# A change to a kernel

A Trainium2 kernel in raw Bass. Each change is traced through the code before it is run; then its result is given, and at the end why.

## The inputs

The reference program's inputs, by name, type and shape:

~~~text
L0_attn_x: float32 [8, 1024, 256]
L0_attn_W_kv: float32 [256, 64]
L0_attn_g_kv: float32 [64]
L0_attn_W_kdec: float32 [64, 256]
L0_attn_W_vdec: float32 [64, 256]
L0_attn_W_q: float32 [256, 128]
L0_attn_W_qdec: float32 [128, 256]
L0_attn_W_krope: float32 [256, 512]
L0_attn_W_qrope: float32 [128, 512]
L0_attn_W_o: float32 [256, 256]
L0_ffn_Wm: float32 [256, 256]
L0_ffn_bm: float32 [256]
L0_ffn_expert_emb: float32 [32, 16]
L0_ffn_W1: float32 [16, 32, 128]
L0_ffn_b1: float32 [16, 128]
L0_ffn_W2: float32 [16, 128, 32]
L0_ffn_b2: float32 [16, 32]
L0_ffn_Wo: float32 [256, 256]
L0_ffn_bo: float32 [256]
L0_c: float32 [8, 256]
L0_wmod: float32 [256, 1536]
~~~

## The kernel

This version passes the check below. Parts that the changes do not touch are left out, as marked.

~~~python
from contextlib import ExitStack
import numpy as np
import concourse.bass as bass
from concourse import mybir
F32 = mybir.dt.float32
F32R = mybir.dt.float32r
BF16 = mybir.dt.bfloat16
ALU = mybir.AluOpType
ACT = mybir.ActivationFunctionType
AX = mybir.AxisListType
P = 128
B, T, C = 8, 1024, 256
NT = T // P
CH = C // P
NH, HD, RD = 16, 16, 32
QD = HD + RD
KVR, QR = 64, 128
HG = 4
NG = NH // HG
HP = 64
NP = NH // 2
MROW = QD
VW = 32
SCALE = float(QD) ** -0.5
NEG = -1e38
PTS = 6
FH, FD, NE, FI = 8, 32, 16, 128
XS = 3 * FD + 2
EPS_RMS, EPS_LN = 1e-6, 1e-5
HALF = 512
def rope_tables():
    inv = 1.0 / 10000.0 ** (np.arange(0, RD, 2, dtype=np.float32) / RD)
    f = np.outer(np.arange(T, dtype=np.float32), inv)
    e = np.concatenate([f, f], -1)
    sign = np.where(np.arange(RD) < RD // 2, -1.0, 1.0).astype(np.float32)
    lay = lambda a: np.ascontiguousarray(np.tile(a.T, (HG, 1))).astype(np.float32)
    return lay(np.cos(e)), lay(np.sin(e) * sign)
class Names:
    pass
def build(nc, dram):
    L = Names()
    L.x = dram["x"]
    L.w_kv = dram["w_kv"]
    L.g_kv = dram["g_kv"]
    L.w_kdec = dram["w_kdec"]
    L.w_vdec = dram["w_vdec"]
    L.w_q = dram["w_q"]
    L.w_qdec = dram["w_qdec"]
    L.w_krope = dram["w_krope"]
    L.w_qrope = dram["w_qrope"]
    L.w_o = dram["w_o"]
    L.wm = dram["wm"]
    L.bm = dram["bm"]
    L.emb = dram["emb"]
    L.w1 = dram["w1"]
    L.b1 = dram["b1"]
    L.w2 = dram["w2"]
    L.b2 = dram["b2"]
    L.wo = dram["wo"]
    L.bo = dram["bo"]
    L.cvec = dram["cvec"]
    L.wmod = dram["wmod"]
    L.cos_t = dram["cos_t"]
    L.sin_t = dram["sin_t"]
    L.out = dram["out"]
    root = ExitStack()
    def sb(name, shape, dt=F32, ctx=None):
        return (ctx or root).enter_context(nc.sbuf_tensor(name, shape, dt))
    def sem(name):
        return root.enter_context(nc.semaphore(name))
    with root:
        L.mod_dram = nc.dram_tensor("mod_rows", [B, 6, C], F32, kind="Internal").ap()
        L.gt_dram = nc.dram_tensor("gate_rows", [FH * NE, T], F32, kind="Internal").ap()
        L.ident = sb("ident", [P, P])
        L.identb = sb("identb", [P, P], BF16)
        L.maskb = sb("maskb", [P, P], BF16)
        L.sum4 = sb("sum4", [P, FD])
        L.ones64 = sb("ones64", [KVR, 1])
        L.wqs = sb("wqs", [P, CH, QR])
        L.wkvs = sb("wkvs", [P, CH, KVR])
        L.wkr = sb("wkr", [P, CH, NH * RD])
        L.wqr = sb("wqr", [QR, NH * RD])
        L.wqc = sb("wqc", [QR, NH * HD])
        L.wkvd = sb("wkvd", [KVR, 2, C])
        L.neg1 = sb("neg1", [1, P])
        L.gkv = sb("gkv", [KVR, 1])
        L.wos = sb("wos", [P, CH, C])
        L.wms = sb("wms", [P, CH, C])
        L.wfs = sb("wfs", [P, CH, C])
        L.embd = sb("embd", [P, 4 * NE])
        L.w1s = sb("w1s", [XS, NE, FI], F32R)
        L.w2s = sb("w2s", [P, NE, FD])
        L.b2c = sb("b2c", [P, 4])
        L.bmc = sb("bmc", [P, CH])
        L.bor = sb("bor", [P, C])
        L.cos = sb("cos", [P, T])
        L.sin = sb("sin", [P, T])
        L.rank = sb("rank", [P, NE])
        L.mhalf = sb("mhalf", [P, NT])
        L.xs = sb("xs", [P, NT, C])
        L.gate = sb("gate", [P, 2, C])
        L.moda = sb("moda", [P, 2, CH])
        L.modc = sb("modc", [P, 2, CH])
        L.stat = sb("stat", [P, NT, 6])
        L.mv = sb("mv", [P, NT, 2])
        L.vare = sb("vare", [P, NT])
        L.rstd = sb("rstd", [P, NT])
        L.ao = sb("ao", [P, NT, C])
        L.ps = root.enter_context(nc.psum_tensor("ps", [P, 8, HALF], F32))
        def bank(n, k=1):
            return L.ps[:, n:n + k, :].rearrange("p b c -> p (b c)")
        L.s_w = sem("s_w")
        L.s_wd = sem("s_wd")
        L.s_ws = sem("s_ws")
        L.s_wm = sem("s_wm")
        L.s_c = sem("s_c")
        L.s_pv = sem("s_pv")
        L.s_pp = sem("s_pp")
        L.s_pa = sem("s_pa")
        L.names_a = ["a_x", "a_mod", "a_rstd", "a_tr", "a_ht", "a_lat", "a_latc", "a_qcc", "a_rsc",
                   "a_vac", "a_sq", "a_ss", "a_r", "p_mm", "p_ev", "p_qc", "p_rs", "p_kc", "p_v", "p_sh", "p_rt",
                   "p_add", "p_one", "p_ng", "p_cq0", "p_cq1", "p_ck0", "p_ck1"] + [f"p_mv{g}" for g in range(NG)]
        L.names_c = ["c_s", "c_exp", "c_sel", "c_pv", "c_o", "c_rp", "c_rd", "c_rs", "c_mf",
                     "c_k1"] + [f"c_row{g}" for g in range(NG)]
        L.names_d = ["d_tr", "d_at", "d_o", "d_x1", "d_st", "d_rstd", "d_xn", "d_tr2", "d_h2", "d_t",
                   "d_t32", "d_hi", "d_lo", "d_x2", "d_lg", "d_r", "d_e", "d_gt", "d_gtc", "d_one", "d_w"]
        L.names_e = ["e_l1", "e_gelu", "e_l2", "e_gb0", "e_gb1", "e_gb2", "e_gb3", "e_gy", "e_add", "e_cs", "e_ct", "e_o", "e_x2",
                   "e_out", "e_xb", "e_gd", "e_nx", "e_nm", "e_nst", "e_nr", "e_nn"]
        L.S = {n: sem(n) for n in L.names_a + L.names_c + L.names_d + L.names_e}
        def clear(eng, names):
            for n in names:
                eng.sem_clear(L.S[n])
        L.bank, L.clear = bank, clear
# ... lines 134 to 138 left out
        with nc.Fori(0, B) as L.img:
# ... lines 140 to 154 left out
                L.mx = sb("mx", [P, 2, HG * NT, 2], F32, att)
# ... lines 156 to 160 left out
            with ExitStack() as ffn:
# ... lines 162 to 166 left out
                with ExitStack() as tmp:
                    L.at = sb("at", [P, CH, T], F32, tmp)
# ... lines 169 to 172 left out
                    L.tlo = sb("tlo", [P, CH, T], F32R, tmp)
                    L.lg = sb("lg", [P, NT * FH, NE], F32, tmp)
                    L.ea = sb("ea", [P, NT * FH, NE], F32, tmp)
                    L.eb = sb("eb", [P, NT * FH, NE], F32, tmp)
                    L.ec = sb("ec", [P, NT * FH, NE], F32, tmp)
                    L.gm = sb("gm", [P, 6, NT * FH], F32, tmp)
                    stage_route(nc, L)
# ... lines 180 to 188 left out
def prologue(nc, e):
    with ExitStack() as ctx:
        def sb(name, shape, dt=F32):
            return ctx.enter_context(nc.sbuf_tensor(name, shape, dt))
        w1t = sb("w1t", [XS, NE, FI])
        w1h = sb("w1h", [XS, NE, FI], F32R)
        w1l = sb("w1l", [XS, NE, FI], F32R)
        ct_ = sb("ct_", [P, CH, B])
        cs_ = sb("cs_", [P, CH, B])
# ... lines 198 to 221 left out
        with nc.Block() as block:
            @block.sync
            def _(sp):
                for dst, src in loads:
                    sp.dma_start(dst, src).then_inc(e.s_w, 16)
                sp.wait_ge(e.s_c, 1)
                for k in range(4):
                    sp.dma_start(e.embd[FD * k:FD * k + FD, NE * k:NE * k + NE], e.emb).then_inc(e.s_wd, 16)
                sp.wait_ge(e.s_pv, 2)
                sp.dma_start(e.w1s[0:32, :, :].bitcast(F32), w1h[0:32, :, :].bitcast(F32)).then_inc(e.s_ws, 16)
                sp.dma_start(e.w1s[32:64, :, :].bitcast(F32), w1l[32:64, :, :].bitcast(F32)).then_inc(e.s_ws, 16)
                sp.dma_start(e.w1s[64:97, :, :].bitcast(F32), w1h[64:97, :, :].bitcast(F32)).then_inc(e.s_ws, 16)
                sp.dma_start(e.w1s[97:98, :, :].bitcast(F32), w1l[97:98, :, :].bitcast(F32)).then_inc(e.s_ws, 16)
                sp.wait_ge(e.s_pv, 12)
                sp.dma_start(e.mod_dram.rearrange("b j c -> b (j c)"), mrow[:, :]).then_inc(e.s_wm, 16)
                sp.wait_ge(e.s_w, 16 * len(loads))
                sp.wait_ge(e.s_wd, 64)
                sp.wait_ge(e.s_ws, 64)
                sp.wait_ge(e.s_wm, 16)
            @block.gpsimd
            def _(g):
                g.memset(e.embd[:, :], 0.0).then_inc(e.s_c, 1)
                g.memset(e.ident[:, :], 0.0).then_inc(e.s_c, 1)
                g.memset(e.maskb[:, :], 0.0).then_inc(e.s_c, 1)
                g.memset(e.ones64[:, :], 1.0).then_inc(e.s_c, 1)
                g.memset(e.mhalf[:, :], -0.5).then_inc(e.s_c, 1)
                g.memset(e.neg1[:, :], -1.0).then_inc(e.s_c, 1)
                for k in range(NE):
                    g.memset(e.rank[:, k:k + 1], float(NE - k)).then_inc(e.s_c, 1)
                g.wait_ge(e.s_c, 3)
                g.affine_select(out=e.ident[:, :], in_=e.ident[:, :], compare_op=ALU.not_equal, fill=1.0,
                                base=0, pattern=[[-1, P]], channel_multiplier=1).then_inc(e.s_c, 1)
                g.affine_select(out=e.maskb[:, :], in_=e.maskb[:, :], compare_op=ALU.is_ge, fill=NEG,
                                base=0, pattern=[[-1, P]], channel_multiplier=1).then_inc(e.s_c, 1)
            consts = 6 + NE + 2
            @block.scalar
            def _(act):
                act.wait_ge(e.s_w, 16 * len(loads))
                nc.scalar.activation(cs_[:, :, :], ct_[:, :, :], ACT.Silu).then_inc(e.s_pa, 1)
            @block.tensor
            def _(pe):
                pe.wait_ge(e.s_pa, 1)
                for n in range(3):
                    for k in range(CH):
                        mm = pe.matmul(e.bank(n)[0:B, :], cs_[:, k, :], wmo[:, k, n * HALF:(n + 1) * HALF],
                                       start=(k == 0), stop=(k == CH - 1))
                mm.then_inc(e.s_pp, 1)
            @block.vector
            def _(v):
                v.wait_ge(e.s_w, 16 * len(loads))
                v.tensor_copy(w1h[:, :, :], w1t[:, :, :]).then_inc(e.s_pv, 1)
                v.wait_ge(e.s_pv, 1)
                v.tensor_tensor(w1l[:, :, :], w1t[:, :, :], w1h[:, :, :].bitcast(F32),
                                ALU.subtract).then_inc(e.s_pv, 1)
                v.tensor_scalar(e.wkvd[:, :, :], e.wkvd[:, :, :], e.gkv[:, 0:1], None, ALU.mult).then_inc(e.s_pv, 1)
                v.wait_ge(e.s_c, consts)
                v.tensor_copy(e.identb[:, :], e.ident[:, :]).then_inc(e.s_pv, 1)
                v.tensor_reduce(e.sum4[:, :], e.ident[:, :].rearrange("p (e o) -> p o e", o=FD), AX.X,
                                ALU.add).then_inc(e.s_pv, 1)
                v.wait_ge(e.s_pp, 1)
                m = mrow[:, :].rearrange("b (j c) -> b j c", c=C)
                v.tensor_copy(mrow[:, :], e.bank(0, 3)[0:B, :]).then_inc(e.s_pv, 1)
                v.wait_ge(e.s_pv, 6)
                v.tensor_scalar(m[:, 1::3, :], m[:, 1::3, :], 1.0, None, ALU.add).then_inc(e.s_pv, 1)
                ga = m[:, 2::3, :]
                v.tensor_scalar(g1[:, :, :], ga, -1.0, None, ALU.mult).then_inc(e.s_pv, 1)
                v.wait_ge(e.s_pv, 8)
                v.tensor_tensor(g2[:, :, :], ga, g1[:, :, :], ALU.max).then_inc(e.s_pv, 1)
                v.wait_ge(e.s_pv, 9)
                v.tensor_scalar(g1[:, :, :], ga, 0.0, 2.0, ALU.is_ge, ALU.mult).then_inc(e.s_pv, 1)
                v.tensor_scalar(g2[:, :, :], g2[:, :, :], 0.25, None, ALU.max).then_inc(e.s_pv, 1)
                v.wait_ge(e.s_pv, 11)
                v.scalar_tensor_tensor(out=ga, in0=g1[:, :, :], scalar=-1.0, in1=g2[:, :, :],
                                       op0=ALU.add, op1=ALU.mult).then_inc(e.s_pv, 1)
def load_next(sp, L, n):
    S = L.S
    for c in range(2):
        src = L.x[bass.ds(n, 1)].rearrange("a (t p) c -> p (a t) c", p=P)
        sp.dma_start(L.ao[:, 4 * c:4 * c + 4, :], src[:, 4 * c:4 * c + 4, :]).then_inc(S["e_nx"], 16)
    md = L.mod_dram[bass.ds(n, 1)]
    for j in range(2):
        for h in range(CH):
            sp.dma_start(L.moda[:, j, h:h + 1],
                         md[:, j, h * P:(h + 1) * P].rearrange("a (p o) -> (a p) o", o=1)).then_inc(S["e_nm"], 16)
def norm_stats(v, L):
    S = L.S
    v.wait_ge(S["e_nx"], 32)
    for t in range(NT):
        v.bn_stats(L.stat[:, t, :], L.ao[:, t, :]).then_inc(S["e_nst"], 1)
    for t in range(NT):
        v.wait_ge(S["e_nst"], t + 1)
        v.bn_aggr(L.mv[:, t, :], L.stat[:, t, :]).then_inc(S["e_nst"], 1)
    v.wait_ge(S["e_nst"], 2 * NT)
    v.tensor_scalar(L.vare[:, :], L.mv[:, :, 1], EPS_LN, None, ALU.add).then_inc(S["e_nst"], 1)
def norm_power(g, L):
    S = L.S
    g.wait_ge(S["e_nst"], 2 * NT + 1)
    g.tensor_tensor(L.rstd[:, :], L.vare[:, :], L.mhalf[:, :], ALU.pow).then_inc(S["e_nr"], 1)
def norm_rows(v, L):
    S = L.S
    v.wait_ge(S["e_nr"], 1)
    for t in range(NT):
        v.tensor_scalar(L.ao[:, t, :], L.ao[:, t, :], L.mv[:, t, 0:1], L.rstd[:, t:t + 1],
                        ALU.subtract, ALU.mult).then_inc(S["e_nn"], 1)
def stage_first(nc, L):
    S = L.S
    with nc.Block() as block:
        @block.sync
        def _(sp):
            load_next(sp, L, 0)
            sp.wait_ge(S["e_nm"], 64)
        @block.vector
        def _(v):
            norm_stats(v, L)
            norm_rows(v, L)
        @block.gpsimd
        def _(g):
            norm_power(g, L)
def stage_attend(nc, L):
    bank, S, img = L.bank, L.S, L.img
    steps = [(c, j) for c in range(2) for j in range(4 * c + 4)]
    NS = len(steps)
    LAG = 2
    SLOTS = (NG + 1) * NS + LAG + 4
    PVB, RING = 4, 5
    SWAP = [(i + RD // 2) % RD for i in range(RD)]
    pairs = [(i, n, pr) for i in range(NT) for n in range(i // 4 + 1) for pr in range(2)]
    PER = len(pairs) // NS
    def first_query(c, j):
        return max(0, j - 4 * c) * P
    def key_range(i, n):
        return slice(n * HALF, min((n + 1) * HALF, (i + 1) * P))
    def main_step(s):
        k = s - NS - LAG
        return (k // NS, k % NS) if 0 <= k < NG * NS else None
    def side_parts(s):
        g, n = s // NS, s % NS
        parts = [[], []]
        if g < NG:
            for k in range(PER):
                parts[k * 2 // PER].append(("pair", g, pairs[PER * n + k]))
            if s == 0:
                parts[0] = [("rope", r) for r in range(4, 4 * NG)] + parts[0]
        return parts
    def row_of(s):
        return s // NS - 1 if s % NS == 0 and 1 <= s // NS <= NG else None
    def sums_of(s):
        k = s - NS - LAG
        if k >= 0 and k % NS == 6 and k // NS < NG:
            return k // NS, 0
        if k >= NS and k % NS == 2:
            return k // NS - 1, 1
        return None
    def rope_of(r):
        return r // 4, r // 2 % 2, r % 2
    def uses(items):
        return sum(2 if item[0] == "pair" else 1 for item in items)
    def ring_uses_to_row(group):
        n = 0
        for s in range(SLOTS):
            parts = side_parts(s)
            n += uses(parts[0])
            if row_of(s) is not None:
                n += 1
                if row_of(s) == group:
                    break
            n += (1 if sums_of(s) else 0) + uses(parts[1])
        return n
    diag = [j >= 4 * c for c, j in steps]
    diag_upto = [2 * sum(diag[:n + 1]) for n in range(NS)]
    DIAG = 2 * sum(diag)
    with nc.Block() as block:
        @block.tensor
        def _(pe):
            for c in range(2):
                for j in range(CH):
                    for t in range(4 * c, 4 * c + 4):
                        mm = pe.transpose(bank(CH * c + j)[:, (t % 4) * P:(t % 4 + 1) * P],
                                          L.xn[:, t, j * P:(j + 1) * P], L.ident[:, :])
                    mm.then_inc(S["a_tr"], 1)
            for c in range(2):
                pe.wait_ge(S["a_ht"], 2 * c + 2)
# ... lines 404 to 408 left out
            def rope(r, out):
                g, isk, c = rope_of(r)
                tk = slice(c * HALF, (c + 1) * HALF)
                hd = slice(g * HG * RD, (g + 1) * HG * RD)
                if isk:
                    for k in range(CH):
                        mm = pe.matmul(out, L.wkr[:, k, hd], L.ht[:, k, tk], start=(k == 0), stop=(k == CH - 1))
                else:
                    mm = pe.matmul(out, L.wqr[:, hd], L.qct[:, tk], start=True, stop=True)
                return mm
            for c in range(2):
# ... lines 420 to 422 left out
            for t in range(NT):
                mm = pe.matmul(bank(0)[:, t:t + 1], L.kvsq[:, t * P:(t + 1) * P], L.ones64[:, :],
                               start=True, stop=True)
            mm.then_inc(S["a_ss"], 1)
            for c in range(2):
                rope(2 + c, bank(4 + c)).then_inc(S["p_mm"], 1)
            pe.wait_ge(S["a_r"], 1)
            for half, b in ((0, 6), (1, 0)):
                for c in range(2):
                    mm = pe.matmul(bank(b + c), L.wqc[:, half * P:(half + 1) * P],
                                   L.qct[:, c * HALF:(c + 1) * HALF], start=True, stop=True)
                mm.then_inc(S["p_qc"], 1)
            pe.wait_ge(S["a_rstd"], 1)
            pe.wait_ge(S["p_ev"], 2)
            for t in range(NT):
                mm = pe.matmul(bank(2 + t // 4)[:, (t % 4) * P:(t % 4 + 1) * P],
                               L.rstd[:, t:t + 1].broadcast_to([P, P]), L.ident[:, :], start=True, stop=True)
            mm.then_inc(S["p_rs"], 1)
            for half, b in ((0, 4), (1, 6)):
                if half == 0:
                    pe.wait_ge(S["p_ev"], 4)
                else:
                    pe.wait_ge(S["a_qcc"], 1)
                for c in range(2):
                    mm = pe.matmul(bank(b + c), L.wkvd[:, 0, half * P:(half + 1) * P],
                                   L.kvt[:, c * HALF:(c + 1) * HALF], start=True, stop=True)
                mm.then_inc(S["p_kc"], 1)
            for half, b in ((0, 0), (1, 2)):
                if half == 0:
                    pe.wait_ge(S["a_qcc"], 2)
                else:
                    pe.wait_ge(S["a_rsc"], 1)
                for t in range(4):
                    tok = slice((4 * half + t) * P, (4 * half + t + 1) * P)
                    mm = pe.matmul(bank(b + t // 2)[:, t % 2 * C:(t % 2 + 1) * C], L.kvt[:, tok], L.wkvd[:, 1, :],
                                   start=True, stop=True)
                mm.then_inc(S["p_v"], 1)
            used = [0]
            def ring():
                r = used[0]
                used[0] += 1
                if r >= 3:
                    pe.wait_ge(S["c_rd"], r - 2)
                return bank(RING + r % 3)
            def scores(g, n, pr):
                c, j = steps[n]
                f = first_query(c, j)
                u = 2 * (NS * g + n) + pr
                if n == 0 and pr == 0:
                    pe.wait_ge(S[f"c_row{g}"], 32)
                    if g == 0:
                        pe.wait_ge(S["a_vac"], 2)
                if u >= 2:
                    pe.wait_ge(S["c_exp"], u - 1)
                for hh in range(2):
                    rows = slice(HP * hh, HP * hh + MROW + 1)
                    mm = pe.matmul(bank(2 * (u % 2) + hh)[:, 0:HALF - f],
                                   L.k2[rows, 2 * g + pr, j * P:(j + 1) * P].bitcast(F32),
                                   L.q2[rows, 2 * g + pr, c * HALF + f:(c + 1) * HALF].bitcast(F32),
                                   start=True, stop=True)
                mm.then_inc(S["c_s"], 1)
            def values(g, n):
                c, j = steps[n]
                f = first_query(c, j)
                N = NS * g + n
                pe.wait_ge(S["c_exp"], 2 * (N + 1))
                pe.wait_ge(S["c_sel"], DIAG * g + diag_upto[n])
                if j == 0 and 2 * g + c:
                    pe.wait_ge(S["c_o"], 2 * g + c)
                for h in range(HG):
                    u = 2 * N + h // 2
                    mm = pe.matmul(bank(PVB)[h * VW:(h + 1) * VW, f:HALF], L.va[:, j, HG * g + h, :],
                                   L.pt[:, u % PTS, h % 2, f:HALF], start=(j == 0), stop=(j == 4 * c + 3))
                mm.then_inc(S["c_pv"], 1)
            def pair(g, i, n, pr):
                keys = key_range(i, n)
                w = keys.stop - keys.start
                diagonal = n == i // 4
                outs = [ring(), ring()]
                for hh in range(2):
                    rows = slice(HP * hh, HP * hh + QD)
                    mm = pe.matmul(outs[hh][:, 0:w], L.q2[rows, 2 * g + pr, i * P:(i + 1) * P],
                                   L.k2[rows, 2 * g + pr, keys], start=True, stop=not diagonal)
                    if not diagonal:
                        mm.then_inc(S["c_rp"], 1)
                if diagonal:
                    for out in outs:
                        pe.matmul(out[:, w - P:w], L.identb[:, :], L.maskb[:, :], start=False,
                                  stop=True).then_inc(S["c_rp"], 1)
            def side(items):
                for item in items:
                    if item[0] == "pair":
                        pair(item[1], *item[2])
                    else:
                        rope(item[1], ring()).then_inc(S["c_rp"], 1)
            def turn_row(g):
                out = ring()
                pe.wait_ge(S["c_mf"], g + 1)
                pe.transpose(out[0:HG * NT, 0:P], L.mxf[:, g % 2, :], L.ident[:, :]).then_inc(S["c_rp"], 1)
            def turn_sums(g, c):
                out = ring()
                pe.wait_ge(S["c_o"], 2 * g + c + 1)
                for t in range(4):
                    mm = pe.transpose(out[:, t * P:(t + 1) * P], L.ot[:, c, t * P:(t + 1) * P], L.ident[:, :])
                mm.then_inc(S["c_rp"], 1)
            for s in range(SLOTS):
                parts = side_parts(s)
                now, before = main_step(s), main_step(s - 1)
                if s == 0:
                    pe.wait_ge(S["p_ev"], 6)
                    side(parts[0][:4 * NG - 4])
                    parts[0] = parts[0][4 * NG - 4:]
                if s < NG * NS and s % NS == 0:
                    pe.wait_ge(S[f"p_mv{s // NS}"], 16 * 2 * HG)
                    if s == 0:
                        pe.wait_ge(S["p_cq0"], 16 * HG)
                        pe.wait_ge(S["p_ck0"], 16 * HG)
                    if s == NS:
                        pe.wait_ge(S["p_cq1"], 16 * (NH - HG))
                        pe.wait_ge(S["p_ck1"], 16 * (NH - HG))
                if now:
                    scores(*now, 0)
                side(parts[0])
                if row_of(s) is not None:
                    turn_row(row_of(s))
                if now:
                    scores(*now, 1)
                if sums_of(s):
                    turn_sums(*sums_of(s))
                if before:
                    values(*before)
                side(parts[1])
                if s < NS + LAG:
                    for _ in range(3):
                        pe.matmul(bank(PVB), L.identb[:, :], L.identb[:, :].unsqueeze(1).broadcast_to([P, 4, P]),
                                  start=True, stop=True)
        @block.vector
        def _(v):
            for c in range(2):
                for j in range(CH):
                    n = CH * c + j
                    v.wait_ge(S["a_tr"], n + 1)
                    v.tensor_scalar(L.ht[:, j, c * HALF:(c + 1) * HALF], bank(n), L.moda[:, 1, j:j + 1],
                                    L.moda[:, 0, j:j + 1], ALU.mult, ALU.add).then_inc(S["a_ht"], 1)
            for c in range(2):
                v.wait_ge(S["a_lat"], 2 * c + 1)
                v.tensor_copy(L.qct[:, c * HALF:(c + 1) * HALF], bank(6 + c)).then_inc(S["a_latc"], 1)
            def rope(r, src, freed):
                c = rope_of(r)[2]
                tk = slice(c * HALF, (c + 1) * HALF)
                if r >= 3:
                    v.wait_ge(S["p_add"], r - 2)
# ... lines 575 to 584 left out
                            ALU.add).then_inc(S["a_r"], 1)
            for c in range(2):
                v.wait_ge(S["p_mm"], 2 + c + 1)
                rope(2 + c, bank(4 + c), S["p_ev"])
            for half, b in ((0, 4), (1, 6)):
                v.wait_ge(S["p_kc"], half + 1)
                v.wait_ge(S["a_rsc"], 1)
                v.tensor_tensor(L.ck[:, half, :], bank(b, 2), L.rsb[:, :], ALU.mult).then_inc(S["p_ev"], 1)
            used = [0]
            def ring():
                used[0] += 1
                v.wait_ge(S["c_rp"], used[0])
                return bank(RING + (used[0] - 1) % 3)
            def largest(g, i, n, pr):
                keys = key_range(i, n)
                for hh in range(2):
                    out = ring()
                    v.tensor_reduce(L.mx[:, g % 2, (2 * hh + pr) * NT + i, n:n + 1], out[:, 0:keys.stop - keys.start],
                                    AX.X, ALU.max).then_inc(S["c_rd"], 1)
            def side(items):
                for item in items:
                    if item[0] == "pair":
                        largest(item[1], *item[2])
                    else:
                        rope(item[1], ring(), S["c_rd"])
            def fold_row(g):
                v.wait_ge(S["c_rd"], used[0])
                v.tensor_reduce(L.mxf[:, g % 2, :], L.mx[:, g % 2, :, :], AX.X, ALU.max).then_inc(S["c_mf"], 1)
            def copy_row(g):
                out = ring()
                if g >= 2:
                    v.wait_ge(S[f"c_row{g - 2}"], 32)
                v.tensor_copy(L.mr[:, g % 2, :], out[0:HG * NT, 0:P]).then_inc(S["c_rd"], 1)
            def normalise(g, c):
                src = ring().rearrange("p (t h w) -> p t h w", t=4, w=VW)
                m = 2 * g + c
                if m == 0:
                    v.wait_ge(S["p_cq0"], 16 * HG)
                    v.wait_ge(S["p_cq1"], 16 * (NH - HG))
                v.reciprocal(L.rs[:, c, :, :], src[:, :, :, HD]).then_inc(S["c_rs"], 1)
                v.wait_ge(S["c_rs"], m + 1)
                dst = L.ao[:, 4 * c:4 * c + 4, g * HG * HD:(g + 1) * HG * HD]
                v.tensor_tensor(dst.rearrange("p t (h d) -> p t h d", d=HD), src[:, :, :, 0:HD],
                                L.rs[:, c, :, :].unsqueeze(3).broadcast_to([P, 4, HG, HD]),
                                ALU.mult).then_inc(S["c_rd"], 1)
            v.memset(L.mx[:, :, :, 1:2], NEG).then_inc(S["c_k1"], 1)
            v.wait_ge(S["c_k1"], 1)
            for s in range(SLOTS):
                parts = side_parts(s)
                side(parts[0])
                if row_of(s) is not None:
                    copy_row(row_of(s))
                if sums_of(s):
                    normalise(*sums_of(s))
                side(parts[1])
                if s < NG * NS and s % NS == NS - 1:
                    fold_row(s // NS)
        @block.scalar
        def _(act):
            for c in range(2):
                act.wait_ge(S["a_lat"], 2 * c + 2)
                nc.scalar.copy(L.kvt[:, c * HALF:(c + 1) * HALF], bank(4 + c)[0:KVR, :]).then_inc(S["a_sq"], 1)
                nc.scalar.activation(L.kvsq[:, c * HALF:(c + 1) * HALF], bank(4 + c)[0:KVR, :],
                                     ACT.Square).then_inc(S["a_sq"], 1)
            for half, b in ((0, 6), (1, 0)):
                act.wait_ge(S["p_qc"], half + 1)
                nc.scalar.copy(L.cq[:, half, :], bank(b, 2)).then_inc(S["a_qcc"], 1)
                if half == 0:
                    act.wait_ge(S["a_qcc"], 1)
                    for h in range(HG):
                        base = HP * (h % 2) + RD
                        act.dma_start(L.q2[base:base + HD, h // 2, :].bitcast(F32),
                                      L.cq[HD * h:HD * h + HD, 0, :]).then_inc(S["p_cq0"], 16)
            act.wait_ge(S["p_rs"], 1)
            nc.scalar.copy(L.rsb[:, :], bank(2, 2)).then_inc(S["a_rsc"], 1)
            act.wait_ge(S["a_rstd"], 1)
            for half, b in ((0, 0), (1, 2)):
                act.wait_ge(S["p_v"], half + 1)
                for t in range(4):
                    tile = 4 * half + t
                    src = bank(b, 2)[:, t * C:(t + 1) * C].rearrange("p (h d) -> p h d", d=HD)
                    ins = nc.scalar.activation(L.va[:, tile, :, 0:HD], src, ACT.Copy, scale=L.rstd[:, tile:tile + 1])
                ins.then_inc(S["a_vac"], 1)
            def weights(g, n, pr):
                c, j = steps[n]
                f = first_query(c, j)
                N = NS * g + n
                u = 2 * N + pr
                act.wait_ge(S["c_s"], u + 1)
                if N >= 3:
                    act.wait_ge(S["c_pv"], N - 2)
                nc.scalar.activation(L.pt[:, u % PTS, :, f:HALF], L.ps[:, 2 * (u % 2):2 * (u % 2) + 2, 0:HALF - f],
                                     ACT.Exp, scale=SCALE).then_inc(S["c_exp"], 1)
            def outputs(g, c):
                m = 2 * g + c
                act.wait_ge(S["c_pv"], NS * g + (4 if c == 0 else NS))
                if m >= 2:
                    act.wait_ge(S["c_rs"], m - 1)
                nc.scalar.copy(L.ot[:, c, :], bank(PVB)).then_inc(S["c_o"], 1)
            for s in range(SLOTS):
                now = main_step(s)
                k = s - NS - LAG
                if now:
                    weights(*now, 0)
                    weights(*now, 1)
                if k >= 0 and k % NS == 4 and k // NS < NG:
                    outputs(k // NS, 0)
                if k >= NS and k % NS == 0:
                    outputs(k // NS - 1, 1)
        @block.gpsimd
        def _(g):
            L.clear(g, L.names_e)
            g.memset(L.va[:, :, :, HD:HD + 1], 1.0).then_inc(S["p_one"], 1)
            g.memset(L.va[:, :, :, HD + 1:VW], 0.0).then_inc(S["p_one"], 1)
            def add(r):
                gr, isk, c = rope_of(r)
                g.wait_ge(S["p_rt"], r + 1)
                if gr:
                    g.wait_ge(S[f"p_mv{gr - 1}"], 16 * 2 * HG)
                g.tensor_tensor(L.rc[:, isk, c * HALF:(c + 1) * HALF], L.rt[:, r % 3, 0, :],
                                L.rt[:, r % 3, 1, :], ALU.add).then_inc(S["p_add"], 1)
            for r in range(2):
                add(r)
            g.wait_ge(S["a_r"], 1)
            g.tensor_tensor(L.rstd[:, :], L.vare[:, :], L.mhalf[:, :], ALU.pow).then_inc(S["a_rstd"], 1)
            for r in range(2, 4):
                add(r)
            def select(gr, n):
                c, j = steps[n]
                f = first_query(c, j)
                for pr in range(2):
                    u = 2 * (NS * gr + n) + pr
                    g.wait_ge(S["c_exp"], u + 1)
                    blk = L.pt[:, u % PTS, :, f:f + P]
                    g.affine_select(out=blk, in_=blk, compare_op=ALU.is_ge, fill=0.0, base=0,
                                    pattern=[[0, 2], [1, P]], channel_multiplier=-1).then_inc(S["c_sel"], 1)
            for s in range(SLOTS):
                now = main_step(s)
                for part in side_parts(s):
                    for item in part:
                        if item[0] == "rope":
                            add(item[1])
                if now and diag[now[1]]:
                    select(*now)
        @block.sync
        def _(sp):
            def move_rope(g, k):
                dst = (L.q2, L.k2)[k]
                sp.wait_ge(S["p_add"], 4 * g + 2 * k + 2)
                for h in range(HG):
                    base = HP * (h % 2)
                    sp.dma_start(dst[base:base + RD, 2 * g + h // 2, :].bitcast(F32),
                                 L.rc[RD * h:RD * h + RD, k, :]).then_inc(S[f"p_mv{g}"], 16)
            def move_content(k, heads, done):
                dst, src = (L.q2, L.k2)[k], (L.cq, L.ck)[k]
                for head in heads:
                    base, h = HP * (head % 2) + RD, head % 8
                    sp.dma_start(dst[base:base + HD, head // 2, :].bitcast(F32),
                                 src[HD * h:HD * h + HD, head // 8, :]).then_inc(done, 16)
            def move_row(g):
                sp.wait_ge(S["c_rd"], ring_uses_to_row(g))
                for hh in range(2):
                    sp.dma_start(L.q2[HP * hh + MROW:HP * hh + MROW + 1, 2 * g:2 * g + 2, :].bitcast(F32),
                                 L.mr[2 * NT * hh:2 * NT * hh + 2 * NT, g % 2, :]).then_inc(S[f"c_row{g}"], 16)
            move_rope(0, 0)
            move_rope(0, 1)
            sp.wait_ge(S["p_ev"], 5)
            move_content(1, range(HG), S["p_ck0"])
            sp.wait_ge(S["a_qcc"], 2)
            move_content(0, range(HG, NH), S["p_cq1"])
            for g in range(1, NG):
                move_rope(g, 0)
                move_rope(g, 1)
            sp.wait_ge(S["p_ev"], 6)
            move_content(1, range(HG, NH), S["p_ck1"])
            for hh in range(2):
                sp.dma_start(L.k2[HP * hh + MROW:HP * hh + MROW + 1, :, :].bitcast(F32)
                             .rearrange("o h (t p) -> o (h t) p", p=P),
                             L.neg1[:, :].unsqueeze(1).broadcast_to([1, NP * NT, P])).then_inc(S["p_ng"], 16)
            for c in range(2):
                src = L.x[bass.ds(img, 1)].rearrange("a (t p) c -> p (a t) c", p=P)
                sp.dma_start(L.xs[:, 4 * c:4 * c + 4, :], src[:, 4 * c:4 * c + 4, :]).then_inc(S["a_x"], 16)
            md = L.mod_dram[bass.ds(img, 1)]
            for k, j in enumerate((3, 4)):
                for h in range(CH):
                    sp.dma_start(L.modc[:, k, h:h + 1],
                                 md[:, j, h * P:(h + 1) * P].rearrange("a (p o) -> (a p) o", o=1)
                                 ).then_inc(S["a_mod"], 16)
            for k, j in enumerate((2, 5)):
                sp.dma_start(L.gate[:, k, :], md[:, j, :].broadcast_to([P, C])).then_inc(S["a_mod"], 16)
            sp.wait_ge(S["p_ng"], 32)
            for g in range(NG):
                move_row(g)
            for g in range(NG):
                sp.wait_ge(S[f"c_row{g}"], 32)
            sp.wait_ge(S["a_x"], 32)
            sp.wait_ge(S["a_mod"], 96)
            sp.wait_ge(S["p_one"], 2)
def stage_route(nc, L):
    S, bank = L.S, L.bank
    G = NT * FH
    with nc.Block() as block:
        @block.tensor
        def _(pe):
            for c in range(2):
                for j in range(CH):
                    for t in range(4 * c, 4 * c + 4):
                        mm = pe.transpose(bank(CH * c + j)[:, (t % 4) * P:(t % 4 + 1) * P],
                                          L.ao[:, t, j * P:(j + 1) * P], L.ident[:, :])
                    mm.then_inc(S["d_tr"], 1)
            pe.wait_ge(S["d_w"], 5)
            for t in range(NT):
                pe.wait_ge(S["d_at"], 2 * (t // 4) + 2)
                if t >= 4:
                    pe.wait_ge(S["d_x1"], t - 3)
                for k in range(CH):
                    mm = pe.matmul(bank(4 + t % 4)[:, 0:C], L.at[:, k, t * P:(t + 1) * P], L.wog[:, k, :],
                                   start=(k == 0), stop=(k == CH - 1))
                mm.then_inc(S["d_o"], 1)
            for c in range(2):
                for j in range(CH):
                    for t in range(4 * c, 4 * c + 4):
                        pe.wait_ge(S["d_xn"], t + 1)
                        mm = pe.transpose(bank(CH * c + j)[:, (t % 4) * P:(t % 4 + 1) * P],
                                          L.xn2[:, t, j * P:(j + 1) * P], L.ident[:, :])
                    mm.then_inc(S["d_tr2"], 1)
            for c in range(2):
                pe.wait_ge(S["d_h2"], 2 * c + 2)
                for j in range(CH):
                    for k in range(CH):
                        mm = pe.matmul(bank(4 + 2 * c + j), L.wms[:, k, j * P:(j + 1) * P],
                                       L.h2t[:, k, c * HALF:(c + 1) * HALF], start=(k == 0), stop=(k == CH - 1))
                    mm.then_inc(S["d_t"], 1)
            for t in range(NT):
                pe.wait_ge(S["d_t32"], 2 * (t // 4) + 2)
                for j in range(CH):
                    o = (t % 4) * P + j * 4 * NE
                    mm = pe.matmul(bank(t // 4)[:, o:o + 4 * NE], L.t32[:, j, t * P:(t + 1) * P], L.embd[:, :],
                                   start=True, stop=True)
            mm.then_inc(S["d_lg"], 1)
            pe.wait_ge(S["d_r"], 17)
            for t in range(NT):
                mm = pe.transpose(bank(2 + t // 4)[:, (t % 4) * P:(t % 4 + 1) * P],
                                  L.eb[:, t * FH:(t + 1) * FH, :].rearrange("p a b -> p (a b)"), L.ident[:, :])
            mm.then_inc(S["d_gt"], 1)
        @block.vector
        def _(v):
# ... lines 832 to 863 left out
            def step(ins):
                done[0] += 1
                ins.then_inc(S["d_r"], 1)
                v.wait_ge(S["d_r"], done[0])
            def wide(a):
                return a.unsqueeze(2).broadcast_to([P, G, NE])
# ... lines 870 to 896 left out
        def _(act):
            for n in range(4):
                c, j = n // 2, n % 2
                act.wait_ge(S["d_tr"], n + 1)
                nc.scalar.copy(L.at[:, j, c * HALF:(c + 1) * HALF], bank(n)).then_inc(S["d_at"], 1)
            for n in range(4):
                c, j = n // 2, n % 2
                act.wait_ge(S["d_t"], n + 1)
                tk = slice(c * HALF, (c + 1) * HALF)
                nc.scalar.activation(L.t32[:, j, tk], bank(4 + n), ACT.Identity,
                                     bias=L.bmc[:, j:j + 1]).then_inc(S["d_t32"], 1)
                act.wait_ge(S["d_t32"], n + 1)
                nc.scalar.copy(L.thi[:, j, tk], L.t32[:, j, tk]).then_inc(S["d_hi"], 1)
            act.wait_ge(S["d_r"], 3)
            nc.scalar.activation(L.ec[:, :, :], L.ec[:, :, :], ACT.Exp).then_inc(S["d_e"], 1)
        @block.gpsimd
        def _(g):
            L.clear(g, L.names_a)
            L.clear(g, L.names_c)
            g.memset(L.x2[3 * FD:XS, :, :].bitcast(F32), 1.0).then_inc(S["d_one"], 1)
            g.wait_ge(S["d_one"], 1)
            g.wait_ge(S["d_st"], 2 * NT + 1)
            g.tensor_tensor(L.rstd[:, :], L.vare[:, :], L.mhalf[:, :], ALU.pow).then_inc(S["d_rstd"], 1)
        @block.sync
        def _(sp):
            for n in range(4):
                c, j = n // 2, n % 2
                tk = slice(c * HALF, (c + 1) * HALF)
                sp.wait_ge(S["d_hi"], n + 1)
                sp.wait_ge(S["d_lo"], n + 1)
                for h in range(4):
                    rows = slice(FD * h, FD * h + FD)
                    for k, src in enumerate((L.thi, L.thi, L.tlo)):
                        sp.dma_start(L.x2[FD * k:FD * k + FD, 4 * j + h, tk].bitcast(F32),
                                     src[rows, j, tk].bitcast(F32)).then_inc(S["d_x2"], 16)
            sp.wait_ge(S["d_x2"], 16 * 48)
def stage_experts(nc, L):
    S, bank = L.S, L.bank
    EG = NE // 4
    NQ = FH * EG
    HM, GB, AC = 8, 4, 5
    EARLY = 18
    with nc.Block() as block:
        @block.tensor
        def _(pe):
            def inner(u):
                h, e = u // NE, u % NE
                if u >= 3:
                    pe.wait_ge(S["e_gelu"], u - 2)
                for c in range(2):
                    mm = pe.matmul(bank(2 * (u % 3) + c), L.w1s[:, e, :], L.x2[:, h, c * HALF:(c + 1) * HALF],
                                   start=True, stop=True)
                mm.then_inc(S["e_l1"], 1)
            def outer(q, c):
                eg = q % EG
                pe.wait_ge(S["e_gelu"], 4 * (q + 1))
                if q:
                    pe.wait_ge(S["e_gy"], 2 * q + c - 1)
                if q == EARLY + 1:
                    pe.wait_ge(S["e_ct"], c + 1)
                for k in range(4):
                    mm = pe.matmul(bank(6 + c)[FD * k:FD * k + FD, :], L.w2s[:, 4 * eg + k, :],
                                   L.hm[:, (4 * q + k) % HM, c * HALF:(c + 1) * HALF], start=True, stop=True)
                mm.then_inc(S["e_l2"], 1)
            def combine(j, q):
                pe.wait_ge(S["e_add"], 12 * (j + 1))
                pe.wait_ge(S["e_gy"], 2 * q + 2)
                for c in range(2):
                    for h in range(4):
                        mm = pe.matmul(bank(6 + c)[FD * h:FD * h + FD, :], L.sum4[:, :],
                                       L.acc[:, (4 * j + h) % AC, c * HALF:(c + 1) * HALF], start=True, stop=True)
                    mm.then_inc(S["e_cs"], 1)
            for u in range(4 * NQ + 5):
                if u < 4 * NQ:
                    inner(u)
                if u >= 6 and u % 4 == 2:
                    outer(u // 4 - 1, 0)
                if u >= 8 and u % 4 == 0:
                    outer(u // 4 - 2, 1)
                    if u // 4 - 2 == EARLY:
                        combine(0, EARLY)
                if u == 4 * NQ:
                    outer(NQ - 1, 0)
                    outer(NQ - 1, 1)
                    break
            combine(1, NQ - 1)
            pe.wait_ge(S["e_ct"], 4)
            for t in range(NT):
                if t >= 6:
                    pe.wait_ge(S["e_x2"], t - 5)
                for k in range(CH):
                    mm = pe.matmul(bank(t % 6)[:, 0:C], L.ct[:, k, t * P:(t + 1) * P], L.wfg[:, k, :],
                                   start=(k == 0), stop=(k == CH - 1))
                mm.then_inc(S["e_o"], 1)
        @block.scalar
        def _(act):
            for u in range(4 * NQ):
                act.wait_ge(S["e_l1"], u + 1)
                if u >= HM:
                    act.wait_ge(S["e_l2"], 2 * (u // 4) - 2)
                nc.scalar.activation(L.hm[:, u % HM, :], bank(2 * (u % 3), 2), ACT.Gelu).then_inc(S["e_gelu"], 1)
        @block.sync
        def _(sp):
            sp.dma_start(L.gt_dram, L.gt[:, :]).then_inc(S["e_gd"], 16)
            sp.wait_ge(S["e_gd"], 16)
            for q in range(NQ):
                if q >= GB:
                    sp.wait_ge(S["e_gy"], 2 * (q - GB) + 2)
                if q == GB:
                    load_next(sp, L, (L.img + 1) & (B - 1))
                for k in range(4):
                    sp.dma_start(L.gb[FD * k:FD * k + FD, q % GB, :],
                                 L.gt_dram[4 * q + k:4 * q + k + 1, :].broadcast_to([FD, T])
                                 ).then_inc(S[f"e_gb{q % GB}"], 16)
            for c in range(2):
                sp.wait_ge(S["e_x2"], 4 * c + 4)
                dst = L.out[bass.ds(L.img, 1)].rearrange("a (t p) c -> p (a t) c", p=P)
                sp.dma_start(dst[:, 4 * c:4 * c + 4, :], L.ob[:, 4 * c:4 * c + 4, :]).then_inc(S["e_out"], 16)
            sp.wait_ge(S["e_out"], 32)
            sp.wait_ge(S["e_nm"], 64)
        @block.vector
        def _(v):
            def gated(q, c):
                h, eg = q // EG, q % EG
                v.wait_ge(S["e_l2"], 2 * q + c + 1)
                if c == 0:
                    v.wait_ge(S[f"e_gb{q % GB}"], 64 * (q // GB + 1))
                tk = slice(c * HALF, (c + 1) * HALF)
                if eg == 0:
                    if h >= AC and c == 0:
                        v.wait_ge(S["e_cs"], 2)
                    dst = L.acc[:, h % AC, tk]
                else:
                    if h and c == 0:
                        v.wait_ge(S["e_add"], 3 * h + eg - 3)
                    dst = L.gy[:, eg - 1, tk]
                v.scalar_tensor_tensor(out=dst, in0=bank(6 + c), scalar=L.b2c[:, eg:eg + 1],
                                       in1=L.gb[:, q % GB, tk], op0=ALU.add, op1=ALU.mult).then_inc(S["e_gy"], 1)
            def gathered(j):
                for c in range(2):
                    v.wait_ge(S["e_cs"], 2 * j + c + 1)
                    v.tensor_copy(L.ct[:, j, c * HALF:(c + 1) * HALF], bank(6 + c)).then_inc(S["e_ct"], 1)
            for q in range(NQ):
                gated(q, 0)
                gated(q, 1)
                if q == 12:
                    norm_stats(v, L)
                if q == 16:
                    norm_rows(v, L)
                if q == EARLY:
                    gathered(0)
            gathered(1)
            v.wait_ge(S["e_xb"], 1)
            for t in range(NT):
                v.wait_ge(S["e_o"], t + 1)
                v.tensor_tensor(L.ob[:, t, :], bank(t % 6)[:, 0:C], L.xs[:, t, :], ALU.add).then_inc(S["e_x2"], 1)
        @block.gpsimd
        def _(g):
            L.clear(g, L.names_d)
            g.tensor_tensor(L.xs[:, :, :], L.xs[:, :, :], L.bog[:, :].unsqueeze(1).broadcast_to([P, NT, C]),
                            ALU.add).then_inc(S["e_xb"], 1)
            for h in range(FH):
                for eg in range(1, EG):
                    q = EG * h + eg
                    if q == 13:
                        norm_power(g, L)
                    g.wait_ge(S["e_gy"], 2 * q + 2)
                    if eg > 1:
                        g.wait_ge(S["e_add"], 3 * h + eg - 1)
                    g.tensor_tensor(L.acc[:, h % AC, :], L.acc[:, h % AC, :], L.gy[:, eg - 1, :],
                                    ALU.add).then_inc(S["e_add"], 1)
_INS = {
# ... lines 1069 to 1075 left out
def kernel(**inputs):
# ... lines 1077 to 1081 left out
    for name, a in [(k, np.ascontiguousarray(inputs[n])) for k, n in _INS.items()] + [("cos_t", cos), ("sin_t", sin)]:
        arrays[f"in_{name}"] = a
        dram[name] = nc.dram_tensor(f"in_{name}", a.shape, mybir.dt.from_np(a.dtype), kind="ExternalInput").ap()
    dram["out"] = nc.dram_tensor("out", (B, T, C), F32, kind="ExternalOutput").ap()
# ... lines 1086 to 1090 left out
~~~

## The check

Each version is built for the chip and then run in the instruction-level simulator with its race detector on. The run must end, and the outputs must be finite and agree with the reference within bounds. A version can fail by a data race, a semaphore race, a deadlock, NaN or inf, wrong values, a read of memory that it has not written, or a refusal by the build. The simulator fills memory that was never written with NaN and refuses most reads of bytes that still belong to an earlier tile.

## Change 1, to the kernel above

~~~diff
--- before.py
+++ after.py
@@ -73,7 +73,8 @@
         L.gt_dram = nc.dram_tensor("gate_rows", [FH * NE, T], F32, kind="Internal").ap()
         L.ident = sb("ident", [P, P])
         L.identb = sb("identb", [P, P], BF16)
-        L.maskb = sb("maskb", [P, P], BF16)
+        L.mka = sb("mka", [P, 2, HP, 2], BF16)
+        L.mkb = sb("mkb", [P, 2, HP, 2], BF16)
         L.sum4 = sb("sum4", [P, FD])
         L.ones64 = sb("ones64", [KVR, 1])
         L.wqs = sb("wqs", [P, CH, QR])
@@ -242,18 +243,27 @@
             def _(g):
                 g.memset(e.embd[:, :], 0.0).then_inc(e.s_c, 1)
                 g.memset(e.ident[:, :], 0.0).then_inc(e.s_c, 1)
-                g.memset(e.maskb[:, :], 0.0).then_inc(e.s_c, 1)
+                g.memset(e.mka[:, :, :, :], 0.0).then_inc(e.s_c, 1)
                 g.memset(e.ones64[:, :], 1.0).then_inc(e.s_c, 1)
                 g.memset(e.mhalf[:, :], -0.5).then_inc(e.s_c, 1)
                 g.memset(e.neg1[:, :], -1.0).then_inc(e.s_c, 1)
                 for k in range(NE):
                     g.memset(e.rank[:, k:k + 1], float(NE - k)).then_inc(e.s_c, 1)
-                g.wait_ge(e.s_c, 3)
+                g.memset(e.mkb[:, :, :, :], 0.0).then_inc(e.s_c, 1)
+                g.wait_ge(e.s_c, 7 + NE)
                 g.affine_select(out=e.ident[:, :], in_=e.ident[:, :], compare_op=ALU.not_equal, fill=1.0,
                                 base=0, pattern=[[-1, P]], channel_multiplier=1).then_inc(e.s_c, 1)
-                g.affine_select(out=e.maskb[:, :], in_=e.maskb[:, :], compare_op=ALU.is_ge, fill=NEG,
-                                base=0, pattern=[[-1, P]], channel_multiplier=1).then_inc(e.s_c, 1)
-            consts = 6 + NE + 2
+                for h in range(2):
+                    g.wait_ge(e.s_c, 8 + NE + 4 * h)
+                    rows = slice(HP * h, HP * h + HP)
+                    for out, cmp, fill, pattern in (
+                            (e.mka[rows, 0, :, :], ALU.not_equal, 1.0, [[-1, HP], [0, 2]]),
+                            (e.mka[rows, 1, :, 0], ALU.not_equal, 1.0, [[-1, HP]]),
+                            (e.mkb[rows, 0, :, :], ALU.is_ge, NEG, [[-1, HP], [0, 2]]),
+                            (e.mkb[rows, 1, :, 1], ALU.not_equal, NEG, [[-1, HP]])):
+                        g.affine_select(out=out, in_=out, compare_op=cmp, fill=fill,
+                                        base=0, pattern=pattern, channel_multiplier=1).then_inc(e.s_c, 1)
+            consts = 7 + NE + 1 + 8
             @block.scalar
             def _(act):
                 act.wait_ge(e.s_w, 16 * len(loads))
@@ -344,6 +354,7 @@
     LAG = 2
     SLOTS = (NG + 1) * NS + LAG + 4
     PVB, RING = 4, 5
+    FILL = 6
     SWAP = [(i + RD // 2) % RD for i in range(RD)]
     pairs = [(i, n, pr) for i in range(NT) for n in range(i // 4 + 1) for pr in range(2)]
     PER = len(pairs) // NS
@@ -380,12 +391,12 @@
         n = 0
         for s in range(SLOTS):
             parts = side_parts(s)
-            n += uses(parts[0])
+            n += uses(parts[0]) + uses(parts[1])
             if row_of(s) is not None:
                 n += 1
                 if row_of(s) == group:
                     break
-            n += (1 if sums_of(s) else 0) + uses(parts[1])
+            n += 1 if sums_of(s) else 0
         return n
     diag = [j >= 4 * c for c, j in steps]
     diag_upto = [2 * sum(diag[:n + 1]) for n in range(NS)]
@@ -506,9 +517,14 @@
                     if not diagonal:
                         mm.then_inc(S["c_rp"], 1)
                 if diagonal:
-                    for out in outs:
-                        pe.matmul(out[:, w - P:w], L.identb[:, :], L.maskb[:, :], start=False,
-                                  stop=True).then_inc(S["c_rp"], 1)
+                    for part in range(2):
+                        for hh, out in enumerate(outs):
+                            rows = slice(HP * hh, HP * hh + HP)
+                            mm = pe.matmul(out[:, w - P:w], L.mka[rows, part, :, :].rearrange("p a b -> p (a b)"),
+                                           L.mkb[rows, part, :, :].rearrange("p a b -> p (a b)"),
+                                           start=False, stop=part == 1)
+                            if part == 1:
+                                mm.then_inc(S["c_rp"], 1)
             def side(items):
                 for item in items:
                     if item[0] == "pair":
@@ -543,17 +559,17 @@
                 if now:
                     scores(*now, 0)
                 side(parts[0])
+                if now:
+                    scores(*now, 1)
+                side(parts[1])
                 if row_of(s) is not None:
                     turn_row(row_of(s))
-                if now:
-                    scores(*now, 1)
                 if sums_of(s):
                     turn_sums(*sums_of(s))
                 if before:
                     values(*before)
-                side(parts[1])
                 if s < NS + LAG:
-                    for _ in range(3):
+                    for _ in range(FILL):
                         pe.matmul(bank(PVB), L.identb[:, :], L.identb[:, :].unsqueeze(1).broadcast_to([P, 4, P]),
                                   start=True, stop=True)
         @block.vector
@@ -597,9 +613,10 @@
                 return bank(RING + (used[0] - 1) % 3)
             def largest(g, i, n, pr):
                 keys = key_range(i, n)
+                w = keys.stop - keys.start
                 for hh in range(2):
                     out = ring()
-                    v.tensor_reduce(L.mx[:, g % 2, (2 * hh + pr) * NT + i, n:n + 1], out[:, 0:keys.stop - keys.start],
+                    v.tensor_reduce(L.mx[:, g % 2, (2 * hh + pr) * NT + i, n:n + 1], out[:, 0:w],
                                     AX.X, ALU.max).then_inc(S["c_rd"], 1)
             def side(items):
                 for item in items:
@@ -631,12 +648,15 @@
             v.wait_ge(S["c_k1"], 1)
             for s in range(SLOTS):
                 parts = side_parts(s)
+                if s == 0:
+                    side(parts[0][:4 * NG - 4])
+                    parts[0] = parts[0][4 * NG - 4:]
                 side(parts[0])
+                side(parts[1])
                 if row_of(s) is not None:
                     copy_row(row_of(s))
                 if sums_of(s):
                     normalise(*sums_of(s))
-                side(parts[1])
                 if s < NG * NS and s % NS == NS - 1:
                     fold_row(s // NS)
         @block.scalar
~~~

### Trace

1. The hunks, in order.
 - build: `maskb` [128,128] bf16 becomes `mka` and `mkb`, each [128,2,64,2] bf16.
 - prologue, Pool: two memsets, a new wait, eight selects on half-partition slices, `consts`; semaphore `s_c`.
 - stage_attend: `FILL = 6`.
 - `ring_uses_to_row`: `parts[1]` counted before the row; feeds `move_row` waits on `c_rd`.
 - `pair`: one K=128 mask matmul per bank becomes two K=64 matmuls per bank; ring banks 5 to 7, `c_rp`.
 - PE loop: `scores(*now, 1)` and `side(parts[1])` move ahead of `turn_row`, `turn_sums` and `values`; 6 filler matmuls into bank 4.
 - `largest`: local `w`, same slice.
 - DVE loop: `parts[1]` moves ahead of `copy_row` and `normalise`; s = 0 splits `parts[0]`.
 build, prologue and rope are partly left out; every printed use of `maskb` is replaced.

2. Counts of `s_c`. Memsets: embd, ident, mka, ones64, mhalf, neg1 give 6; rank gives 16, total 22; mkb makes 23. `g.wait_ge(e.s_c, 7 + NE)` waits 23, so all zeros are in place. The ident select makes 24. For h=0 the wait is 8+16+0 = 24, met; four selects give 28. For h=1 the wait is 8+16+4 = 28, met; four more give 32. `consts = 7 + NE + 1 + 8` is 32. Vector waits for exactly the total, and SP's `wait_ge(e.s_c, 1)` still follows the embd memset, the first on Pool. No count is short or unreachable.

3. Do the four unspaced selects in one half touch each other's bytes? Per partition, part 0 of `mka` is bytes 0 to 255 and part 1 bytes 256 to 511; `mkb` is another tensor. The in-place reads cover only the select's own slice, whose zeros were waited for at 23. Halves 0:64 and 64:128 are different partitions, with a wait between. PE reads come in a later block, and the Vector wait on 32 puts all Pool writes before the prologue's end. Closed. Shapes: [64,64,2] against `[[-1, HP], [0, 2]]`, and [64,64] against `[[-1, HP]]`; they agree.

4. Is the mask the same matrix? With r the row within the half, part 0 of `mka` is 1 where r = q//2, for both q of a pair. Part 0 of `mkb` keeps 0 where r − a ≥ 0, so it holds NEG where k//2 > r. Product: NEG where k//2 > q//2. Part 1: `mka[..., 0]` gives 1 at q = 2r; `mkb[..., 1]` gives NEG at k = 2r+1. Product: NEG at even q, k = q+1. Examples: q=4,k=5 comes from part 1; q=5,k=4 gets none; q=5,k=6 comes from part 0; q=127 gets none. The union is exactly k > q, without overlap, so no sum reaches −2e38.

5. Does `channel_multiplier` count from the slice's first partition at rows 64:128? The printed code assumes so; the older selects all start at partition 0, and the Trainium skill does not say. If it counted absolutely, for h=1 p is 64 to 127 and a at most 63: the `not_equal` tests would all keep 0, so the mask of hh=1 would be zero. What would follow? `largest` would then take a maximum over future keys too. That value is only a shift subtracted through row `MROW`, it cancels in `normalise` through the ones column, and `select` zeroes future weights anyway. A larger finite shift changes results only through underflow. So even the bad reading need not break the output.

6. New matmul operands. `mka[rows, part]` flattens to [64,128] with contiguous columns, `mkb` likewise: K=64, M=128, N=128 in bf16, starting at partition 0 or 64. Output goes to `out[:, w-P:w]`, inside one bank. The Trainium skill allows row tiles at 0/32/64/96 and warns that two row tiles writing one bank at the same time collide. Do they? For hh=0, the score matmul uses rows 0:48 and the masks rows 0:64, all to `outs[0]`; for hh=1 rows 64:112 and 64:128, all to `outs[1]`. The two outs are consecutive ring uses, hence different banks. Reuse by another tile is separated by `c_rd`. Closed by `rows = slice(HP * hh, HP * hh + HP)` paired with `outs[hh]`.

7. Accumulation. The start=True score sets columns 0:w on all four quadrants, then both masks add with start=False. The interleaving hh0, hh1, hh0, hh1 never issues a second start in either bank. `c_rp` rises only at part 1, once per bank, in bank order: 2 per pair, matching Vector's two `ring()` calls. The skill states that matmuls complete in program order, so the part 1 increment covers part 0.

8. Ring order. PE per slot: parts[0], parts[1], row, sums. Vector: parts[0], parts[1], `copy_row`, `normalise`. Both agree. At s = 0 both run 12 ropes, then the pair; splitting changes nothing on Vector. PER = 24//12 = 2, so 4 uses a slot. Row 0: slots 0 to 11 use 12+48 = 60, slot 12 adds 4, the row is use 65; `ring_uses_to_row(0)` returns 65. Row 1: slots 13 to 23 add 44, sums at s=20 add 1, slot 24 adds 4, the row is 115, and the function agrees. The row is the last counted use, so `move_row` reads `mr` after its copy.

9. Can the new order deadlock? At s=12, PE runs parts of group 1 before `turn_row(0)`. Those need `c_rd` of older uses only; Vector does `fold_row(0)` at the end of s=11 from uses already issued, then consumes the parts, then `copy_row`. `turn_row(0)` waits `c_mf` 1, already produced. `scores(0,0)` at s=14 waits `c_row0`, issued after s=12. At s=20 `turn_sums(0,0)` waits `c_o` 1: ACT needs `c_pv` 4, and values n=0..4 were issued by s=19. At s=28 `turn_sums(0,1)` needs `c_pv` 12; values n=11 was issued at s=26. `scores(N,1)` ahead of `values(N-1)` waits `c_exp` 2N, that is ACT's step N−1, which needs values N−4. Closed; last row at s=48 and last sums at s=64 lie below SLOTS = 66.

10. Filler. Six matmuls into bank 4 in slots 0 to 13. Bank 4's earlier reader is Vector's `ck` product, covered by `pe.wait_ge(S["p_ev"], 6)`. First `values` is at s=15 with start=True. Nobody reads filler. Closed. `identb` is still written in the prologue. SBUF grows by 1024 − 256 = 768 bytes per partition; the total cannot be formed.

11. Weighing. No count, order or bank rule is broken. The riskiest new access is the pair of half-array mask matmuls, closed by each row half having its own ring bank and by part 1 carrying the increment. Residual doubt: partition numbering of the half selects, which the softmax shift tolerates, and the small space growth. The forecast is a pass.

Verdict before the run: it passes the check (chance of passing: 91 in 100).

### Result

The version passed the check. It also gave the right result on a Trainium2 chip.

## Why change 1 passed

A near version failed with a data race:

~~~text
RaceCondition: Serialization hazard (Pool instruction with Q7 core 4 reading SBUF partitions 64-79 then Pool instruction with Q7 core 0 reading SBUF partitions 64-79): the earlier instruction is Pool instruction #29 and engine Pool is only synchronized with Pool instructions through #27 when the current instruction issues; two Q7 cores both reading, or both writing, the same 16 SBUF partitions at the same time can corrupt data and hang the Pool engine (seen on trn2 hardware). Make the Pool engine wait for the earlier instruction's completion before it issues the current one.
Earlier instruction:
[cut]
~~~

From that version to this one:

~~~diff
--- before.py
+++ after.py
@@ -254,6 +254,6 @@
                 g.affine_select(out=e.ident[:, :], in_=e.ident[:, :], compare_op=ALU.not_equal, fill=1.0,
                                 base=0, pattern=[[-1, P]], channel_multiplier=1).then_inc(e.s_c, 1)
-                done = 8 + NE
                 for h in range(2):
+                    g.wait_ge(e.s_c, 8 + NE + 4 * h)
                     rows = slice(HP * h, HP * h + HP)
                     for out, cmp, fill, pattern in (
~~~

The easiest place to break is the Pool engine's move from selects that start at partition 0 to selects on `rows = slice(HP * h, HP * h + HP)`. Q7 cores count from an operand's start partition. In the `ident` select (start 0) core 4 serves partitions 64-79. In an h = 1 select (start 64) core 0 serves the same partitions.

The near version had no wait in the loop, only the wait for 23 before the `ident` select. Its message names core 4, then core 0, on 64-79. Earlier instruction #29 is likely the `ident` select and the later one likely the first h = 1 select; the text is cut.

Here `g.wait_ge(e.s_c, 8 + NE + 4 * h)` waits for 24 at h = 0, which includes the `ident` select. At h = 1 it waits for 28, covering the h = 0 selects; those stay on 0-63, so 24 already closes this pair. The memsets are closed by the wait for 23.

The trace in hindsight. The forecast was right. Step 2 decided it: its 23, 24, 28 and 32 recount correctly, and the wait for 24 is the protection. Step 3 tested only bytes; it never asked which Q7 core serves 64-79 when a select starts at 64, so the real risk was closed by the right line without its reason.

Step 11 is false in "The riskiest new access is the pair of half-array mask matmuls": the near run failed on the half-partition selects.

Step 5 left the reading of `channel_multiplier` open; the pass does not settle it, since the step shows that both readings may give the right output. The run settles the space doubt of steps 10 and 11. The counts of steps 8 and 9 (65, 115, 48, 64, 66) hold.

To carry over. When a Pool instruction's operand begins at a new start partition, map each Q7 core to its 16 partitions, and check that a wait or an explicit drain on Pool separates it from earlier Pool instructions in which a different core also reads, or also writes, those partitions, even where the buffers differ.
